# Start-up order of the first expert products and first x transposes on the tensor engine, with the matching order of the first loads

A Trainium2 kernel in raw Bass, reviewed for correctness before it was run.

## The reference

~~~python
import numpy as np
import jax
import jax.numpy as jnp
def _softmax(x, axis=-1):
    return jax.nn.softmax(x, axis=axis)
def _gelu(x):
    return jax.nn.gelu(x, approximate=True)
def _silu(x):
    return jax.nn.silu(x)
def _sigmoid(x):
    return jax.nn.sigmoid(x)
def _layernorm(x, axis=-1, eps=1e-05):
    m = jnp.mean(x, axis=axis, keepdims=True)
    v = jnp.var(x, axis=axis, keepdims=True)
    return (x - m) / jnp.sqrt(v + eps)
def _scatter_add(tgt, idx, src, axis=0):
    return tgt.at[idx].add(src)
def _segment_sum(src, seg, n):
    return jax.ops.segment_sum(src, seg, n)
kernel_name = 'mk_adaln_ffn_d1_seqx_r4_321f85'
def setup_inputs(seed: int=0):
    np.random.seed(seed)
    _w = jnp.asarray
    def _rec_inputs():
        import jax
        import jax.numpy as jnp
        _rk = jax.random.key(seed)
        x = -0.000125 + 0.9999 * jax.random.normal(jax.random.fold_in(_rk, 1), (8, 256, 1024), jnp.float32)
        _lenS = 256 - jax.random.randint(jax.random.fold_in(_rk, 7), (8,), 0, max(1, 256 // 4) + 1, jnp.int32)
        _lenS2 = 256 - jax.random.randint(jax.random.fold_in(_rk, 8), (8,), 0, max(1, 256 // 4) + 1, jnp.int32)
        itok_B_3_7 = jax.random.randint(jax.random.fold_in(_rk, 11), (8,), 3, 8, jnp.int32)
        return (x, itok_B_3_7)
    x, itok_B_3_7 = _rec_inputs()
    def _L0_cond_setup():
        import jax, jax.numpy as jnp
        import numpy as np
        RANK = 16
        ALPHA = 16.0
        SCALING = ALPHA / RANK
        N_ADAPTERS = 8
        IN_F = 1024
        OUT_F = 1024
        BATCH = 4
        SEQ = 512
        key = jax.random.key(seed)
        kx, ka, kb, ki = jax.random.split(key, 4)
        x = jax.random.normal(kx, (BATCH, SEQ, IN_F), dtype=jnp.float32)
        A = jax.random.normal(ka, (N_ADAPTERS, OUT_F, RANK), dtype=jnp.float32) * 0.02
        B = jax.random.normal(kb, (N_ADAPTERS, RANK, IN_F), dtype=jnp.float32) * 0.02
        adapter_ids = jax.random.randint(ki, (BATCH,), 0, N_ADAPTERS, dtype=jnp.int32)
        return {'x': x, 'A': A, 'B': B, 'adapter_ids': adapter_ids}
    _L0_cond_all = _L0_cond_setup()
    _L0_cond_in = {k: v for k, v in _L0_cond_all.items() if k in ('A', 'B')}
    del _L0_cond_all
    def _L0_ffn_setup():
        import jax, jax.numpy as jnp
        import numpy as np
        TOP_K = 2
        key = jax.random.key(seed)
        k1, k2, k3 = jax.random.split(key, 3)
        B, S, H, O, E = (32, 1, 1024, 1024, 8)
        x = jax.random.normal(k1, (B, S, H), dtype=jnp.float32)
        gate_w = jax.random.normal(k2, (H, E), dtype=jnp.float32) * 0.02
        expert_w = jax.random.normal(k3, (E, H, O), dtype=jnp.float32) * 0.02
        return {'x': x, 'gate_w': gate_w, 'expert_w': expert_w}
    _L0_ffn_all = _L0_ffn_setup()
    _L0_ffn_in = {k: v for k, v in _L0_ffn_all.items() if k in ('gate_w', 'expert_w')}
    del _L0_ffn_all
    return {'x': x, 'itok_B_3_7': itok_B_3_7, 'L0_cond_A': _L0_cond_in['A'], 'L0_cond_B': _L0_cond_in['B'], 'L0_ffn_gate_w': _L0_ffn_in['gate_w'], 'L0_ffn_expert_w': _L0_ffn_in['expert_w']}
def reference(x, itok_B_3_7, L0_cond_A, L0_cond_B, L0_ffn_gate_w, L0_ffn_expert_w):
    import jax
    import jax.numpy as jnp
    def _L0_cond_ref(x, A, B, adapter_ids):
        import jax, jax.numpy as jnp
        import numpy as np
        RANK = 16
        ALPHA = 16.0
        SCALING = ALPHA / RANK
        N_ADAPTERS = 8
        IN_F = 1024
        OUT_F = 1024
        BATCH = 4
        SEQ = 512
        B_sel = B[adapter_ids]
        A_sel = A[adapter_ids]
        Bx = jnp.einsum('bni,bri->bnr', x, B_sel)
        out = jnp.einsum('bnr,bor->bno', Bx, A_sel)
        return out * SCALING
    def _L0_ffn_ref(x, gate_w, expert_w):
        import jax, jax.numpy as jnp
        import numpy as np
        TOP_K = 2
        E = expert_w.shape[0]
        gate_logits = jnp.einsum('bsh,he->bse', x, gate_w)
        top_vals, top_idx = jax.lax.top_k(gate_logits, TOP_K)
        probs = jax.nn.softmax(top_vals, axis=-1)
        onehot = jax.nn.one_hot(top_idx, E, dtype=x.dtype)
        w_e = jnp.einsum('bsk,bske->bse', probs, onehot)
        expert_out = jnp.einsum('bsh,eho->bseo', x, expert_w)
        out = jnp.einsum('bseo,bse->bso', expert_out, w_e)
        return out
    x = x + _L0_ffn_ref(_L0_cond_ref(x, L0_cond_A, L0_cond_B, itok_B_3_7), L0_ffn_gate_w, L0_ffn_expert_w)
    return x
_drawn_inputs = setup_inputs
def setup_inputs(seed=0):
    import zlib
    import numpy as np
    out = dict(_drawn_inputs(seed))
    spreads = {}
    factors = {}
    for name, (base, spread) in spreads.items():
        noise = np.random.default_rng([zlib.crc32(name.encode()), seed]).standard_normal(out[name].shape)
        drawn = base * np.exp(spread * noise) if base else spread * noise
        out[name] = jnp.asarray(drawn.astype(out[name].dtype))
    for name, factor in factors.items():
        out[name] = (out[name] * factor).astype(out[name].dtype)
    return out
~~~

## The kernel before

This version passed the check below.

~~~python
from contextlib import ExitStack
import concourse.bass as bass
from concourse import mybir
P = 128
Q = 32
F32 = mybir.dt.float32
I32 = mybir.dt.int32
U32 = mybir.dt.uint32
ALU = mybir.AluOpType
ACT = mybir.ActivationFunctionType
AX_X = mybir.AxisListType.X
TOP = 2
LANES8 = 8
DMA = 16
ROUTE_OPS = 15
GAP_OP = 5
AG_STEPS = 2
LAG = 2
BEGIN = 2
WARM_UP = 7
KEEP_WARM = 2
def adaln_ffn(nc, x, ids, A, B, gate_w, W, out):
    NB, S, D = x.shape
    NA, H, R = A.shape
    E, _, O = W.shape
    J = S // P
    C = D // P
    CG = C // 2
    K = H // P
    HALF = K // 2
    N = 512
    BLOCKS = O // N
    PAIRS = E // 2
    STEPS = BLOCKS * E
    RG = R + E
    BANKS = 4
    QUADS = P // Q
    assert RG <= Q and C % QUADS == 0
    assert NA * R == P and E * R == P and 2 * R == Q and NB == E and E == LANES8 and J == 2 and BLOCKS == 2
    x_dram = x.rearrange("b (p j) i -> p b j i", j=J)
    out_dram = out.rearrange("b (p j) o -> p b j o", j=J)
    A_dram = A.rearrange("a (p k) r -> p a (k r)", k=K)
    W_dram = W.rearrange("e (p k) o -> p e k o", k=K)
    gate_dram = gate_w.rearrange("(p k) e -> p k e", k=K)
    with ExitStack() as ctx:
        def sb(name, shape, dt=F32):
            return ctx.enter_context(nc.sbuf_tensor(name, shape, dt))
        def bank(name, shape):
            return ctx.enter_context(nc.psum_tensor(name, shape, F32))
        def sem(name):
            return ctx.enter_context(nc.semaphore(name))
        ids_sb = sb("ids_sb", [P, NB], I32)
        odd_i = sb("odd_i", [P, NB], I32)
        odd_f = sb("odd_f", [P, NB])
        ident = sb("ident", [P, P])
        count_up = sb("count_up", [P, R])
        other = sb("other", [P, E])
        own = sb("own", [P, NA])
        AG_own = sb("AG_own", [P, NA, E])
        slot_expert = sb("slot_expert", [P, NB, E])
        A_sb = sb("A_sb", [P, NA, K * R])
        A_T = [sb(f"A_T{v}", [P, K, P]) for v in range(2)]
        B_sb = sb("B_sb", [P, D])
        gate_sb = sb("gate_sb", [P, K, E])
        gate_wide = sb("gate_wide", [P, K, Q])
        AG = sb("AG", [P, E])
        AG_T = sb("AG_T", [P, P])
        BG = sb("BG", [P, NA, C, Q])
        BG_now = [sb(f"BG_now{q}", [P, C, Q]) for q in range(2)]
        W_sb = [sb(f"W_sb{n}", [P, HALF, N]) for n in range(4)]
        M_sb = sb("M_sb", [P, BLOCKS * NA, N])
        x_in = [sb(f"x_in{q}", [P, J, D]) for q in range(2)]
        x_keep = sb("x_keep", [P, NB, J, D])
        xT = sb("xT", [P, C, J * P])
        BxT = sb("BxT", [P, J * P])
        Bx = [sb(f"Bx{q}", [P, J, RG]) for q in range(2)]
        top = sb("top", [P, J, LANES8])
        top_no = sb("top_no", [P, J, LANES8], U32)
        top_nof = sb("top_nof", [P, J, TOP])
        gap = sb("gap", [P, J])
        exp_gap = sb("exp_gap", [P, J])
        total = sb("total", [P, J])
        prob = sb("prob", [P, J, TOP])
        hot = sb("hot", [P, J, TOP, E])
        w_e = sb("w_e", [P, J, E])
        G = [sb(f"G{q}", [P, J, E, R]) for q in range(2)]
        GT = sb("GT", [P, NB, J * P])
        GT_now = [sb(f"GT_now{q}", [P, J, P]) for q in range(2)]
        ps_P = bank("ps_P", [P, BANKS, N])
        ps_X = [bank(f"ps_X{g}", [P, N]) for g in range(2)]
        ps_B = [bank(f"ps_B{q}", [P, N]) for q in range(2)]
        BX_AT = J * P
        ps_F = [ps_X, ps_B]
        BG_banks = (ps_P[:, 2, :], ps_P[:, 3, :], ps_B[1], ps_B[0])
        A_landed = sem("A_landed")
        B_landed = sem("B_landed")
        ids_landed = sem("ids_landed")
        gate_landed = sem("gate_landed")
        x_landed = [sem(f"x_landed{q}") for q in range(2)]
        W_landed = [sem(f"W_landed{n}") for n in range(4)]
        W_begun = sem("W_begun")
        zeroed = sem("zeroed")
        own_steps = sem("own_steps")
        consts_made = sem("consts_made")
        A_turned = [sem(f"A_turned{half}") for half in range(2)]
        tables = sem("tables")
        gate_widened = sem("gate_widened")
        AG_T_done = sem("AG_T_done")
        AG_T_copied = sem("AG_T_copied")
        AG_done = sem("AG_done")
        BG_done = sem("BG_done")
        BG_copied = sem("BG_copied")
        xT_done = sem("xT_done")
        xT_copied = [sem(f"xT_copied{g}") for g in range(2)]
        BG_staged = sem("BG_staged")
        BxT_done = sem("BxT_done")
        BxT_copied = sem("BxT_copied")
        x_kept = sem("x_kept")
        Bx_done = sem("Bx_done")
        routed = sem("routed")
        exp_done = sem("exp_done")
        GT_done = sem("GT_done")
        GT_copied = sem("GT_copied")
        GT_staged = sem("GT_staged")
        W_used = sem("W_used")
        slots_freed = sem("slots_freed")
        odd_rows = sem("odd_rows")
        even_rows = sem("even_rows")
        last_wholes = sem("last_wholes")
        F_done = sem("F_done")
        F_added = sem("F_added")
        stored = [sem(f"stored{blk}") for blk in range(2)]
        block = ctx.enter_context(nc.Block())
        def whole(copy, pair, j, odd_adapter):
            blk, i = pair // PAIRS, pair % PAIRS
            n = (2 * pair + (0 if odd_adapter else 1)) % BANKS
            return copy(M_sb[Q * i:Q * i + Q, blk * NA + 2 * j + odd_adapter, :], ps_P[Q * j:Q * j + Q, n, :])
        def first_half(copy, pair, j, odd_adapter):
            blk, i = pair // PAIRS, pair % PAIRS
            n = (2 * pair + (1 if odd_adapter else 0)) % BANKS
            return copy(M_sb[Q * i:Q * i + R, blk * NA + 2 * j + odd_adapter, :], ps_P[Q * j:Q * j + R, n, :])
        def store_tile(engine, b, j):
            columns = slice(N, 2 * N)
            engine.dma_start(out_dram[:, b, j, columns], x_keep[:, b, j, columns]).then_inc(stored[1], DMA)
        def store(engine, b, blk):
            columns = slice(blk * N, (blk + 1) * N)
            engine.dma_start(out_dram[:, bass.ds(b, 1), :, columns].rearrange("p b j n -> p (b j) n"),
                             x_keep[:, bass.ds(b, 1), :, columns].rearrange("p b j n -> p (b j) n")
                             ).then_inc(stored[blk], DMA)
        def turn_A(copy, half, version):
            chunks = slice(half * HALF, (half + 1) * HALF)
            if version == 0:
                copy(A_T[0][:, chunks, :].rearrange("p k (a r) -> p k a r", a=NA),
                     A_sb[:].rearrange("p a (k r) -> p k a r", k=K)[:, chunks]).then_inc(A_turned[half], 1)
            else:
                swapped = A_T[1][:].rearrange("p k (j h r) -> p k j h r", h=2, r=R)
                given = A_sb[:].rearrange("p (j h) (k r) -> p k j h r", h=2, k=K)
                for h in range(2):
                    copy(swapped[:, chunks, :, h, :], given[:, chunks, :, 1 - h, :]).then_inc(A_turned[half], 1)
        @block.sync
        def _(sp):
            def place(trip, q):
                step = trip * 2 + q
                return step & (E - 1), ((step >> (E.bit_length() - 1)) & (BLOCKS - 1)) * N
            def load_W(e, column, q, half):
                n = 2 * q + half
                sp.dma_start(W_sb[n][:],
                             W_dram[:, bass.ds(e, 1), half * HALF:(half + 1) * HALF, bass.ds(column, N)]
                             .rearrange("p e k o -> p (e k) o")).then_inc(W_landed[n], DMA)
            def load_x(b, q):
                sp.dma_start(x_in[q][:], x_dram[:, bass.ds(b, 1)].rearrange("p b j i -> p (b j) i")
                             ).then_inc(x_landed[q], DMA)
            def load_ahead(trip, with_x):
                for q in range(2):
                    e, column = (sp.snap(v) for v in place(trip, q))
                    for half in range(2):
                        sp.wait_ge(W_used, trip * 4 + (2 * q + half - 3))
                        sp.sem_inc(slots_freed, 1)
                        load_W(e, column, q, half)
                    if with_x:
                        b = trip * 2 + q
                        sp.wait_ge(x_kept, b - 1)
                        sp.sem_inc(slots_freed, 1)
                        sp.wait_ge(xT_done, b * (2 * J) - 2 * J)
                        sp.sem_inc(slots_freed, 1)
                        load_x(b, q)
            sp.dma_start(A_sb[:], A_dram).then_inc(A_landed, DMA)
            sp.dma_start(W_sb[0][:, 0:BEGIN, :], W_dram[:, 0, 0:BEGIN, 0:N]).then_inc(W_begun, DMA)
            sp.dma_start(W_sb[0][:, BEGIN:, :], W_dram[:, 0, BEGIN:HALF, 0:N]).then_inc(W_landed[0], DMA)
            load_W(0, 0, 0, 1)
            sp.dma_start(B_sb[:], B.rearrange("a r i -> (a r) i")).then_inc(B_landed, DMA)
            load_x(0, 0)
            load_W(1, 0, 1, 0)
            load_W(1, 0, 1, 1)
            load_x(1, 1)
            with sp.Fori(1, PAIRS) as trip:
                load_ahead(trip, True)
            with sp.Fori(PAIRS, STEPS // 2) as trip:
                load_ahead(trip, False)
            for first, end, blk in ((NB - LAG - 2, NB, 0), (NB, 2 * NB - 2, 1)):
                with sp.Fori(first, end) as u:
                    sp.wait_ge(F_added, u * J + J)
                    sp.sem_inc(slots_freed, 1)
                    store(sp, u - blk * NB, blk)
            for b in range(NB - 2, NB):
                for j in range(J):
                    sp.wait_ge(F_added, (NB + b) * J + j + 1)
                    store_tile(sp, b, j)
            sp.wait_ge(stored[0], NB * DMA)
            sp.wait_ge(stored[1], (NB - 2 + 2 * J) * DMA)
        @block.gpsimd
        def _(pool):
            nc.gpsimd.memset(ident[:], 0.0).then_inc(zeroed, 1)
            pool.wait_ge(zeroed, 1)
            nc.gpsimd.affine_select(out=ident[:], in_=ident[:], compare_op=ALU.not_equal, fill=1.0, base=0,
                                    pattern=[[-1, P]], channel_multiplier=1).then_inc(consts_made, 1)
            nc.gpsimd.iota(count_up[:], pattern=[[1, R]], base=0, channel_multiplier=0,
                           allow_small_or_imprecise_dtypes=True).then_inc(consts_made, 1)
            for half, value in enumerate((1.0, -1.0)):
                nc.gpsimd.memset(other[:].rearrange("p (i h) -> p i h", h=2)[:, :, half], value).then_inc(consts_made, 1)
            nc.gpsimd.memset(own[:], 1.0).then_inc(own_steps, 1)
            pool.wait_ge(own_steps, 1)
            nc.gpsimd.affine_select(out=own[:], in_=own[:], compare_op=ALU.is_ge, fill=0.0, base=0,
                                    pattern=[[-R, NA]], channel_multiplier=1).then_inc(own_steps, 1)
            pool.wait_ge(own_steps, 2)
            nc.gpsimd.affine_select(out=own[:], in_=own[:], compare_op=ALU.is_ge, fill=0.0, base=R - 1,
                                    pattern=[[R, NA]], channel_multiplier=-1).then_inc(own_steps, 1)
            nc.gpsimd.memset(gate_wide[:], 0.0).then_inc(zeroed, 1)
            nc.gpsimd.memset(BG[:, :, :, RG:], 0.0).then_inc(zeroed, 1)
            pool.wait_ge(zeroed, 3)
            pool.wait_ge(gate_landed, DMA)
            nc.gpsimd.tensor_copy(gate_wide[:, :, 0:E], gate_sb[:]).then_inc(gate_widened, 1)
            def stage_BG(b, q):
                a = pool.value_load(ids_sb[0:1, bass.ds(b, 1)], min_val=0, max_val=NA - 1)
                nc.gpsimd.tensor_copy(BG_now[q][:].rearrange("p c n -> p (c n)"),
                                      BG[:, bass.ds(a, 1), :, :].rearrange("p b c n -> p (b c n)")).then_inc(BG_staged, 1)
            def keep_x(trip, q):
                pool.wait_ge(x_landed[q], trip * DMA + DMA)
                nc.gpsimd.tensor_copy(x_keep[:, bass.ds(trip * 2 + q, 1), :, :].rearrange("p b j i -> p (b j) i"),
                                      x_in[q][:]).then_inc(x_kept, 1)
            pool.wait_ge(ids_landed, DMA)
            pool.wait_ge(BG_copied, 2 * len(BG_banks))
            for q in range(2):
                stage_BG(q, q)
                keep_x(0, q)
            with pool.Fori(1, NB // 2) as trip:
                for q in range(2):
                    pool.wait_ge(BxT_done, trip * 2 + (q - 1))
                    stage_BG(trip * 2 + q, q)
                    keep_x(trip, q)
        @block.scalar
        def _(act):
            act.dma_start(gate_sb[:], gate_dram).then_inc(gate_landed, DMA)
            act.dma_start(ids_sb[:], ids.rearrange("(a b) -> a b", a=1).to_broadcast([P, NB])).then_inc(ids_landed, DMA)
            def copy_BG():
                for n, ps in enumerate(BG_banks):
                    act.wait_ge(BG_done, n + 1)
                    v = ps[:, 0:2 * (P + NA * E)].rearrange("p (c n) -> p c n", c=2)
                    nc.scalar.copy(BG[:, :, 2 * n:2 * n + 2, 0:R],
                                   v[:, :, 0:P].rearrange("p c (a r) -> p a c r", a=NA)).then_inc(BG_copied, 1)
                    nc.scalar.copy(BG[:, :, 2 * n:2 * n + 2, R:RG],
                                   v[:, :, P:].rearrange("p c (a e) -> p a c e", a=NA)).then_inc(BG_copied, 1)
            def copy_xT(b, j):
                act.wait_ge(xT_done, (b * J + j) * 2 + 1)
                nc.scalar.copy(xT[:, 0:CG, j * P:(j + 1) * P],
                               ps_X[0][:].rearrange("p (c t) -> p c t", c=CG)).then_inc(xT_copied[0], 1)
            def odd_adapters(pair, part):
                if part is whole:
                    act.wait_ge(W_used, 4 * pair + 4)
                else:
                    act.wait_ge(odd_rows, 2 * pair + 1)
                    act.wait_ge(even_rows, 2 * pair + 1)
                for j in range(PAIRS):
                    last = part(nc.scalar.copy, pair, j, 1)
                last.then_inc(odd_rows, 1)
            def odd_adapters_after(step):
                if step >= 1:
                    odd_adapters((step - 1) // 2, whole if step % 2 else first_half)
            def copy_GT(b):
                act.wait_ge(GT_done, b + 1)
                nc.scalar.copy(GT[:, b, :], ps_B[b % 2][:, 0:J * P]).then_inc(GT_copied, 1)
            def exps(b):
                act.wait_ge(routed, b * ROUTE_OPS + GAP_OP)
                nc.scalar.activation(exp_gap[:], gap[:], ACT.Exp).then_inc(exp_done, 1)
            def copy_BxT(b):
                act.wait_ge(BxT_done, b + 1)
                nc.scalar.copy(BxT[:], ps_B[b % 2][:, 0:J * P]).then_inc(BxT_copied, 1)
            def stage_GT(u):
                if u >= 2:
                    act.wait_ge(F_done, (u - 1) * J)
                nc.scalar.copy(GT_now[u % 2][:].rearrange("p j t -> p (j t)"), GT[:, u % NB, :]).then_inc(GT_staged, 1)
            act.wait_ge(A_landed, DMA)
            turn_A(nc.scalar.copy, 1, 0)
            turn_A(nc.scalar.copy, 1, 1)
            act.wait_ge(AG_T_done, 1)
            nc.scalar.copy(AG_T[:], ps_B[1][:, 0:P]).then_inc(AG_T_copied, 1)
            copy_BG()
            for b in range(NB):
                if b:
                    copy_BxT(b - 1)
                copy_xT(b, 0)
                if b:
                    exps(b - 1)
                odd_adapters_after(b)
                copy_xT(b, 1)
                if b:
                    copy_GT(b - 1)
            copy_BxT(NB - 1)
            odd_adapters_after(E)
            exps(NB - 1)
            for step in range(E + 1, STEPS - 1):
                odd_adapters_after(step)
                if step == E + 1:
                    copy_GT(NB - 1)
                    act.wait_ge(GT_copied, NB)
                u = step - E - LAG
                if u + 1 >= 0:
                    stage_GT(u + 1)
                if u - 1 >= 0:
                    act.wait_ge(F_added, u * J)
                    store(act, u - 1, 0)
            pair = STEPS // 2 - 1
            act.wait_ge(W_used, 4 * pair + 2)
            for j in range(PAIRS):
                last = whole(nc.scalar.copy, pair, j, 1)
            last.then_inc(odd_rows, 1)
            stage_GT(NB - LAG)
            act.wait_ge(W_used, 4 * pair + 4)
            for j in range(1, PAIRS):
                whole(nc.scalar.copy, pair, j, 0).then_inc(last_wholes, 1)
            act.wait_ge(odd_rows, 2 * pair + 1)
            for j in range(1, PAIRS):
                first_half(nc.scalar.copy, pair, j, 1)
            stage_GT(NB - LAG + 1)
            act.wait_ge(last_wholes, PAIRS - 1)
            for j in range(2, PAIRS):
                last = first_half(nc.scalar.copy, pair, j, 0)
            last.then_inc(odd_rows, 1)
            for u in range(NB, 2 * NB):
                stage_GT(u)
        @block.vector
        def _(dve):
            done = [0]
            def table_step(ins):
                done[0] += 1
                ins.then_inc(tables, 1)
                dve.wait_ge(tables, done[0])
            dve.wait_ge(A_landed, DMA)
            for version in range(2):
                turn_A(nc.vector.tensor_copy, 0, version)
            dve.wait_ge(own_steps, 3)
            dve.wait_ge(AG_done, 1)
            parts = ps_B[0][:, 0:P].rearrange("p (n m) -> p m n", n=QUADS)
            table_step(nc.vector.tensor_reduce(AG[:], parts[:, 0:E, :], AX_X, ALU.add))
            table_step(nc.vector.tensor_tensor(AG_own[:], AG[:].unsqueeze(1).to_broadcast([P, NA, E]),
                                              own[:].unsqueeze(2).to_broadcast([P, NA, E]), ALU.mult))
            assert done[0] == AG_STEPS
            dve.wait_ge(consts_made, 4)
            dve.wait_ge(ids_landed, DMA)
            table_step(nc.vector.tensor_scalar(odd_i[:], ids_sb[:], 1, None, ALU.bitwise_and))
            table_step(nc.vector.tensor_copy(odd_f[:], odd_i[:]))
            table_step(nc.vector.tensor_tensor(slot_expert[:], odd_f[:].unsqueeze(2).to_broadcast([P, NB, E]),
                                              other[:].unsqueeze(1).to_broadcast([P, NB, E]), ALU.mult))
            table_step(nc.vector.tensor_tensor(slot_expert[:], slot_expert[:],
                                              count_up[:, 0:E].unsqueeze(1).to_broadcast([P, NB, E]), ALU.add))
            def copy_xT(b, j):
                dve.wait_ge(xT_done, (b * J + j) * 2 + 2)
                nc.vector.tensor_copy(xT[:, CG:, j * P:(j + 1) * P],
                                      ps_X[1][:].rearrange("p (c t) -> p c t", c=CG)).then_inc(xT_copied[1], 1)
            def route(b):
                q = b % 2
                n = [0]
                def step(ins):
                    n[0] += 1
                    ins.then_inc(routed, 1)
                def steps_done():
                    dve.wait_ge(routed, b * ROUTE_OPS + n[0])
                dve.wait_ge(Bx_done, b + 1)
                parts = ps_B[q][:, BX_AT:].rearrange("p (j n m) -> p j m n", j=J, n=QUADS)
                step(nc.vector.tensor_reduce(Bx[q][:], parts[:, :, 0:RG, :], AX_X, ALU.add))
                steps_done()
                step(nc.vector.memset(total[:], 1.0))
                for j in range(J):
                    step(nc.vector.max(top[:, j, :], Bx[q][:, j, R:RG]))
                steps_done()
                step(nc.vector.tensor_tensor(gap[:], top[:, :, 1], top[:, :, 0], ALU.subtract))
                for j in range(J):
                    step(nc.vector.max_index(top_no[:, j, :], top[:, j, :], Bx[q][:, j, R:RG]))
                steps_done()
                step(nc.vector.tensor_copy(top_nof[:], top_no[:, :, 0:TOP]))
                steps_done()
                hot_jk = hot[:].rearrange("p j k e -> p (j k) e")
                step(nc.vector.tensor_tensor(hot_jk,
                                             slot_expert[:, b, :].unsqueeze(1).to_broadcast([P, J * TOP, E]),
                                             top_nof[:].rearrange("p j k -> p (j k)").unsqueeze(2)
                                             .to_broadcast([P, J * TOP, E]), ALU.is_equal))
                dve.wait_ge(exp_done, b + 1)
                step(nc.vector.tensor_tensor(total[:], total[:], exp_gap[:], ALU.add))
                steps_done()
                step(nc.vector.reciprocal(prob[:, :, 0], total[:]))
                steps_done()
                step(nc.vector.tensor_tensor(prob[:, :, 1], prob[:, :, 0], exp_gap[:], ALU.mult))
                steps_done()
                step(nc.vector.tensor_tensor(hot_jk, hot_jk, prob[:].rearrange("p j k -> p (j k)").unsqueeze(2)
                                             .to_broadcast([P, J * TOP, E]), ALU.mult))
                steps_done()
                step(nc.vector.tensor_tensor(w_e[:], hot[:, :, 0, :], hot[:, :, 1, :], ALU.add))
                steps_done()
                for j in range(J):
                    last = nc.vector.tensor_tensor(G[q][:, j, :, :],
                                                   Bx[q][:, j, 0:R].unsqueeze(1).to_broadcast([P, E, R]),
                                                   w_e[:, j, :].unsqueeze(2).to_broadcast([P, E, R]), ALU.mult)
                step(last)
                assert n[0] == ROUTE_OPS
            def even_adapters(pair, part):
                if part is whole:
                    dve.wait_ge(W_used, 4 * pair + 4)
                else:
                    dve.wait_ge(even_rows, 2 * pair + 1)
                    dve.wait_ge(odd_rows, 2 * pair + 1)
                for j in range(PAIRS):
                    last = part(nc.vector.tensor_copy, pair, j, 0)
                last.then_inc(even_rows, 1)
            def even_adapters_after(step):
                if step >= 1:
                    even_adapters((step - 1) // 2, whole if step % 2 else first_half)
            def add(u, q, blk):
                b = u - blk * NB
                for j in range(J):
                    dve.wait_ge(F_done, u * J + (j + 1))
                    v = x_keep[:, bass.ds(b, 1), j, blk * N:(blk + 1) * N].rearrange("p b n -> p (b n)")
                    nc.vector.tensor_tensor(v, v, ps_F[q][j][:], ALU.add).then_inc(F_added, 1)
            for b in range(NB):
                copy_xT(b, 0)
                if b:
                    route(b - 1)
                even_adapters_after(b)
                copy_xT(b, 1)
            even_adapters_after(E)
            route(NB - 1)
            dve.wait_ge(x_kept, NB)
            for step in range(E + 1, STEPS - 1):
                even_adapters_after(step)
                if step - E >= LAG:
                    add(step - E - LAG, step % 2, 0)
            last_pair = STEPS // 2 - 1
            dve.wait_ge(W_used, 2 * STEPS)
            whole(nc.vector.tensor_copy, last_pair, 0, 0).then_inc(even_rows, 1)
            dve.wait_ge(odd_rows, 2 * last_pair + 1)
            first_half(nc.vector.tensor_copy, last_pair, 0, 1)
            dve.wait_ge(last_wholes, 1)
            dve.wait_ge(even_rows, 2 * last_pair + 1)
            for j in range(2):
                last = first_half(nc.vector.tensor_copy, last_pair, j, 0)
            last.then_inc(even_rows, 1)
            add(NB - LAG - 1, (NB - LAG - 1) % 2, 0)
            for u in range(NB - LAG, NB):
                add(u, u % 2, 0)
            with dve.Fori(PAIRS, 2 * PAIRS) as trip:
                for q in range(2):
                    add(trip * 2 + q, q, 1)
        @block.tensor
        def _(pe):
            def experts_product(trip, q, half, waits):
                step = trip * 2 + q
                n = 2 * q + half
                out_bank = ps_P[:, bass.ds((trip & 1) * 2 + q, 1), :].rearrange("p b n -> p (b n)")
                if waits and (q, half) == (0, 0):
                    pe.wait_ge(odd_rows, trip * 2 - 2)
                    pe.wait_ge(even_rows, trip * 2 - 2)
                first = isinstance(step, int) and step == 0 and half == 0
                if not first:
                    pe.wait_ge(W_landed[n], trip * DMA + DMA)
                for k in range(HALF):
                    if first and k == BEGIN:
                        pe.wait_ge(W_landed[n], DMA)
                    kk = half * HALF + k
                    last = nc.tensor.matmul(out_bank, A_T[q][:, kk, :], W_sb[n][:, k, :],
                                            start=(kk == 0), stop=(kk == K - 1))
                last.then_inc(W_used, 1)
            def x_transposes(trip, q, j):
                b = trip * 2 + q
                if j == 0:
                    pe.wait_ge(x_landed[q], trip * DMA + DMA)
                for g in range(2):
                    if not (isinstance(b, int) and b == 0 and j == 0):
                        pe.wait_ge(xT_copied[g], b * J + j)
                    for c in range(CG):
                        cc = g * CG + c
                        last = nc.tensor.transpose(ps_X[g][:, c * P:(c + 1) * P],
                                                   x_in[q][:, j, cc * P:(cc + 1) * P], ident[:])
                    last.then_inc(xT_done, 1)
            def BxT_product(trip, q):
                b = trip * 2 + q
                pe.wait_ge(BG_staged, b + 1)
                for g in range(2):
                    pe.wait_ge(xT_copied[g], b * J + J)
                if not (isinstance(trip, int) and trip == 0):
                    pe.wait_ge(GT_copied, b - 1)
                for c in range(C):
                    n = c % QUADS
                    last = nc.tensor.matmul(ps_B[q][n * Q:(n + 1) * Q, 0:J * P], BG_now[q][:, c, :], xT[:, c, :],
                                            start=(c < QUADS), stop=(c >= C - QUADS), tile_position=(0, n * Q))
                last.then_inc(BxT_done, 1)
            def Bx_transposes(b, q):
                pe.wait_ge(BxT_copied, b + 1)
                for j in range(J):
                    last = nc.tensor.transpose(ps_B[q][:, BX_AT + j * P:BX_AT + (j + 1) * P],
                                               BxT[:, j * P:(j + 1) * P], ident[:])
                last.then_inc(Bx_done, 1)
            def g_transposes(b, q):
                pe.wait_ge(routed, b * ROUTE_OPS + ROUTE_OPS)
                for j in range(J):
                    last = nc.tensor.transpose(ps_B[q][:, j * P:(j + 1) * P],
                                               G[q][:, j, :, :].rearrange("p e r -> p (e r)"), ident[:])
                last.then_inc(GT_done, 1)
            def x_step(trip, q, first):
                experts = (trip, 1) if q == 0 else (trip + 1, 0)
                x_transposes(trip, q, 0)
                if not first:
                    Bx_transposes(trip * 2 + (q - 1), 1 - q)
                experts_product(*experts, 0, not (isinstance(trip, int) and trip == 0))
                x_transposes(trip, q, 1)
                experts_product(*experts, 1, False)
                if not first:
                    g_transposes(trip * 2 + (q - 1), 1 - q)
                BxT_product(trip, q)
            def final(trip, q, blk, waits):
                u = trip * 2 + q
                a = pe.value_load(ids_sb[0:1, bass.ds(u - blk * NB, 1)], min_val=0, max_val=NA - 1)
                pe.wait_ge(GT_staged, u + 1)
                for j in range(J):
                    if waits:
                        pe.wait_ge(F_added, u * J + (j + 1 - 2 * J))
                    nc.tensor.matmul(ps_F[q][j][:], GT_now[q][:, j, :],
                                     M_sb[:, bass.ds(a + blk * NA, 1), :].rearrange("p b n -> p (b n)"),
                                     start=True, stop=True).then_inc(F_done, 1)
            def warm(products):
                for _ in range(products):
                    nc.tensor.matmul(ps_X[0][:, 0:P], ident[:], ident[:], start=True, stop=True)
            pe.wait_ge(consts_made, 1)
            warm(WARM_UP)
            pe.wait_ge(gate_widened, 1)
            for k in range(K):
                if k % HALF == 0:
                    pe.wait_ge(A_turned[k // HALF], 1)
                n = k % QUADS
                last = nc.tensor.matmul(ps_B[1][n * Q:(n + 1) * Q, 0:P], gate_wide[:, k, :], A_T[0][:, k, :],
                                        start=(k < QUADS), stop=(k >= K - QUADS), tile_position=(0, n * Q))
            last.then_inc(AG_T_done, 1)
            warm(KEEP_WARM)
            pe.wait_ge(AG_T_copied, 1)
            nc.tensor.transpose(ps_B[0][:, 0:P], AG_T[:], ident[:]).then_inc(AG_done, 1)
            pe.wait_ge(W_begun, DMA)
            for half in range(2):
                experts_product(0, 0, half, False)
            pe.wait_ge(B_landed, DMA)
            pe.wait_ge(tables, AG_STEPS)
            for n, ps in enumerate(BG_banks):
                for c in range(2):
                    chunk = B_sb[:, (2 * n + c) * P:(2 * n + c + 1) * P]
                    at = c * (P + NA * E)
                    nc.tensor.transpose(ps[:, at:at + P], chunk, ident[:])
                    last = nc.tensor.matmul(ps[:, at + P:at + P + NA * E], chunk,
                                            AG_own[:].rearrange("p a e -> p (a e)"), start=True, stop=True)
                last.then_inc(BG_done, 1)
            for half in range(2):
                pe.wait_ge(A_turned[half], 3)
            for q in range(2):
                x_step(0, q, q == 0)
            with pe.Fori(1, PAIRS) as trip:
                for q in range(2):
                    x_step(trip, q, False)
            experts_product(PAIRS, 1, 0, True)
            Bx_transposes(NB - 1, 1)
            experts_product(PAIRS, 1, 1, True)
            def block1_trip(trip, final_waits):
                for q in range(2):
                    experts_product(trip, q, 0, True)
                    if not final_waits and q == 0:
                        g_transposes(NB - 1, 1)
                    experts_product(trip, q, 1, True)
                    final(trip - (PAIRS + LAG // 2), q, 0, final_waits)
            pe.wait_ge(ids_landed, DMA)
            block1_trip(PAIRS + 1, False)
            with pe.Fori(PAIRS + 2, 2 * PAIRS) as trip:
                block1_trip(trip, True)
            for q in range(2):
                final(PAIRS - 1, q, 0, True)
            pe.wait_ge(odd_rows, STEPS)
            pe.wait_ge(even_rows, STEPS)
            for q in range(2):
                final(PAIRS, q, 1, True)
            with pe.Fori(PAIRS + 1, 2 * PAIRS) as trip:
                for q in range(2):
                    final(trip, q, 1, True)
def kernel(x, itok_B_3_7, L0_cond_A, L0_cond_B, L0_ffn_gate_w, L0_ffn_expert_w):
    import numpy as np
    import concourse.bacc as bacc
    from concourse.bass_utils import run_bass_kernel_spmd
    nc = bacc.Bacc("TRN2", target_bir_lowering=False, num_devices=1)
    given = {"x": x, "ids": itok_B_3_7, "A": L0_cond_A, "B": L0_cond_B, "gate_w": L0_ffn_gate_w,
             "W": L0_ffn_expert_w}
    arrays, args = {}, []
    for name, a in given.items():
        a = np.ascontiguousarray(a)
        arrays[f"{name}_dram"] = a
        args.append(nc.dram_tensor(f"{name}_dram", a.shape, mybir.dt.from_np(a.dtype), kind="ExternalInput").ap())
    result = nc.dram_tensor("out_dram", arrays["x_dram"].shape, F32, kind="ExternalOutput").ap()
    adaln_ffn(nc, *args, result)
    r = run_bass_kernel_spmd(nc, [arrays], core_ids=[0])
    return r.results[0]["out_dram"]
~~~

## The change

The change reorders the first trip so that the tensor engine has expert work to do while the first block of x is still arriving. The sync queue loads the first half of expert 1's weights ahead of x block 0, and a dedicated `first_x_step` runs that product before the first transposes. `experts_product` gains a chunk range, so half a product can be split around other work. The range replaces the special case for step 0, and in the first step it gives the copies out of `ps_X` time to run under two matmuls between the two groups of transposes. `x_step` loses its `first` flag because only later blocks use it now.

~~~diff
--- before.py
+++ after.py
@@ -188,10 +188,10 @@
             sp.dma_start(W_sb[0][:, 0:BEGIN, :], W_dram[:, 0, 0:BEGIN, 0:N]).then_inc(W_begun, DMA)
             sp.dma_start(W_sb[0][:, BEGIN:, :], W_dram[:, 0, BEGIN:HALF, 0:N]).then_inc(W_landed[0], DMA)
             load_W(0, 0, 0, 1)
             sp.dma_start(B_sb[:], B.rearrange("a r i -> (a r) i")).then_inc(B_landed, DMA)
+            load_W(1, 0, 1, 0)
             load_x(0, 0)
-            load_W(1, 0, 1, 0)
             load_W(1, 0, 1, 1)
             load_x(1, 1)
             with sp.Fori(1, PAIRS) as trip:
                 load_ahead(trip, True)
@@ -460,25 +460,22 @@
                 for q in range(2):
                     add(trip * 2 + q, q, 1)
         @block.tensor
         def _(pe):
-            def experts_product(trip, q, half, waits):
-                step = trip * 2 + q
+            def experts_product(trip, q, half, waits, begin=0, end=HALF):
                 n = 2 * q + half
                 out_bank = ps_P[:, bass.ds((trip & 1) * 2 + q, 1), :].rearrange("p b n -> p (b n)")
                 if waits and (q, half) == (0, 0):
                     pe.wait_ge(odd_rows, trip * 2 - 2)
                     pe.wait_ge(even_rows, trip * 2 - 2)
-                first = isinstance(step, int) and step == 0 and half == 0
-                if not first:
+                if end == HALF:
                     pe.wait_ge(W_landed[n], trip * DMA + DMA)
-                for k in range(HALF):
-                    if first and k == BEGIN:
-                        pe.wait_ge(W_landed[n], DMA)
+                for k in range(begin, end):
                     kk = half * HALF + k
                     last = nc.tensor.matmul(out_bank, A_T[q][:, kk, :], W_sb[n][:, k, :],
                                             start=(kk == 0), stop=(kk == K - 1))
-                last.then_inc(W_used, 1)
+                if end == HALF:
+                    last.then_inc(W_used, 1)
             def x_transposes(trip, q, j):
                 b = trip * 2 + q
                 if j == 0:
                     pe.wait_ge(x_landed[q], trip * DMA + DMA)
@@ -513,19 +510,25 @@
                 for j in range(J):
                     last = nc.tensor.transpose(ps_B[q][:, j * P:(j + 1) * P],
                                                G[q][:, j, :, :].rearrange("p e r -> p (e r)"), ident[:])
                 last.then_inc(GT_done, 1)
-            def x_step(trip, q, first):
+            def x_step(trip, q):
                 experts = (trip, 1) if q == 0 else (trip + 1, 0)
                 x_transposes(trip, q, 0)
-                if not first:
-                    Bx_transposes(trip * 2 + (q - 1), 1 - q)
+                Bx_transposes(trip * 2 + (q - 1), 1 - q)
                 experts_product(*experts, 0, not (isinstance(trip, int) and trip == 0))
                 x_transposes(trip, q, 1)
                 experts_product(*experts, 1, False)
-                if not first:
-                    g_transposes(trip * 2 + (q - 1), 1 - q)
+                g_transposes(trip * 2 + (q - 1), 1 - q)
                 BxT_product(trip, q)
+            def first_x_step():
+                experts_product(0, 1, 0, False)
+                x_transposes(0, 0, 0)
+                pe.wait_ge(W_landed[3], DMA)
+                experts_product(0, 1, 1, False, 0, BEGIN)
+                x_transposes(0, 0, 1)
+                experts_product(0, 1, 1, False, BEGIN, HALF)
+                BxT_product(0, 0)
             def final(trip, q, blk, waits):
                 u = trip * 2 + q
                 a = pe.value_load(ids_sb[0:1, bass.ds(u - blk * NB, 1)], min_val=0, max_val=NA - 1)
                 pe.wait_ge(GT_staged, u + 1)
@@ -551,10 +554,11 @@
             warm(KEEP_WARM)
             pe.wait_ge(AG_T_copied, 1)
             nc.tensor.transpose(ps_B[0][:, 0:P], AG_T[:], ident[:]).then_inc(AG_done, 1)
             pe.wait_ge(W_begun, DMA)
-            for half in range(2):
-                experts_product(0, 0, half, False)
+            experts_product(0, 0, 0, False, 0, BEGIN)
+            experts_product(0, 0, 0, False, BEGIN, HALF)
+            experts_product(0, 0, 1, False)
             pe.wait_ge(B_landed, DMA)
             pe.wait_ge(tables, AG_STEPS)
             for n, ps in enumerate(BG_banks):
                 for c in range(2):
@@ -565,13 +569,13 @@
                                             AG_own[:].rearrange("p a e -> p (a e)"), start=True, stop=True)
                 last.then_inc(BG_done, 1)
             for half in range(2):
                 pe.wait_ge(A_turned[half], 3)
-            for q in range(2):
-                x_step(0, q, q == 0)
+            first_x_step()
+            x_step(0, 1)
             with pe.Fori(1, PAIRS) as trip:
                 for q in range(2):
-                    x_step(trip, q, False)
+                    x_step(trip, q)
             experts_product(PAIRS, 1, 0, True)
             Bx_transposes(NB - 1, 1)
             experts_product(PAIRS, 1, 1, True)
             def block1_trip(trip, final_waits):
~~~

## The check

The check is the build for the chip, then a run in the instruction-level simulator with its race detector on. The run must end, and the outputs must be finite and agree with the reference within bounds. The ways it can end:

A. it passes
B. a data race: two accesses to the same memory (SBUF, PSUM or DRAM) that nothing orders, a PSUM bank conflict among them
C. a semaphore race: a wait that different increments can meet, or an increment or clear that is not ordered with a wait and can change what the wait sees
D. deadlock or hang: instructions wait on each other for ever, whether the build finds the cycle, the simulator stops, or the run times out
E. NaN or inf turns up in an output or on the way
F. wrong values: finite, but they differ from the reference by more than the check allows
G. a read of memory that was never written or still holds another tile's data, or an access out of bounds
H. the build refuses the kernel: no space, an operand or instruction that the hardware rules do not allow, or a check of the builder such as low-precision accumulation
I. the chip stops the program with an error

## The review, before the run

The greatest risk is in the new partial calls of `experts_product`, since both the wait and the increment now hang on `end == HALF`. Here K = 8, HALF = 4 and BEGIN = 2.

**Waits on weights.**
- Call (0,0,0) over 0..2 takes no `W_landed` wait. It reads only `W_sb[0][:, 0:2]`, which `pe.wait_ge(W_begun, DMA)` covers.
- Call (0,0,0) over 2..4 waits `W_landed[0] >= 16` before chunk 2, as the old `k == BEGIN` branch did.
- Call (0,0,1) waits `W_landed[1] >= 16`.
- Call (0,1,1) over 0..2 would be unguarded, but `pe.wait_ge(W_landed[3], DMA)` stands directly before it. The second part repeats the same wait harmlessly.

**W_used counts.** Partial calls that end at `BEGIN` do not increment. Steps (0,0) and (0,1) still give 1, 2, 3 and 4 in the order of slots 0 to 3. SP's trip 1 waits for 1, 2, 3 and 4 before it refills slots 0 to 3. Count 4 comes on the matmul of chunk 7 of (0,1), so slot 3 is not overwritten early. ACT and DVE wait for `4 * pair + 4`, which is 4 for pair 0 and means that banks 0 and 1 are complete. The total remains 32, which meets `2 * STEPS`.

**Accumulation.** `start=(kk == 0)` and `stop=(kk == K - 1)` use kk, so a split call neither restarts nor closes a group. The group of (0,1) in `ps_P` bank 1 stays open over both x transposes, which write only `ps_X[0]` and `ps_X[1]`. The Trainium skill's page "PSUM — Partial Sum Buffer" says a starting matmul clears written-bits only within its own bank and quadrants, so bank 1 keeps its bits.

**PSUM reuse.**
- Bank 1 is not among `BG_banks` (`ps_P` 2 and 3, `ps_B[1]`, `ps_B[0]`), so running (0,1) earlier cannot meet ACT's `copy_BG`.
- The next product, (1,0), writes bank 2 with `waits` False, and ACT reads bank 2 in `copy_BG`. What orders them is `BxT_product(0, 0)`: it waits `BG_staged >= 1`, and pool stages only after `BG_copied` reaches 8. That call still ends `first_x_step`, ahead of `x_step(0, 1)`.
- The same chain protects `ps_B[0]`, and `ps_B[1]` for the later product.
- `x_transposes(0, 0, 1)` still waits `xT_copied[g] >= 1` before it overwrites `ps_X`.

**x buffers.** `x_transposes(0, 0, 0)` keeps its own `x_landed[0] >= 16` wait. The refill of `x_in[0]` at b = 2 waits `x_kept >= 1` and `xT_done >= 4`, which is all four transpose groups of block 0. `xT` for block 1 is written after `xT_done` 5 or 6; those transposes follow `BxT_product(0, 0)` in the PE's order.

**Stationary operands.** `A_T[0]` is covered by the `A_turned >= 1` waits before the gate product. `A_T[1]` is covered by `pe.wait_ge(A_turned[half], 3)`, which still precedes `first_x_step`. The three increments are one for version 0 and two for version 1.

**Deadlock.** The moved `load_W(1, 0, 1, 0)` and its neighbours in SP's prologue have no waits, so `W_landed[2]`, `x_landed[0]` and `W_landed[3]` all arrive without the PE. The PE then waits for `xT_copied`, which ACT and DVE give after `xT_done` 1 and 2. ACT reaches `copy_xT` after `copy_BG`, whose `BG_done` increments come earlier in the PE's stream. No cycle appears.

**Semaphore races.** Each load semaphore has one DMA in flight at a time: a refill of a weight slot follows a PE wait on the previous value through `W_used`, and a refill of `x_in` follows the waits on the previous value through `x_kept` and `xT_done`. Swapping two loads with different semaphores and destinations adds no mixed increment.

**Removed flag.** The old first step skipped `Bx_transposes` and `g_transposes`; the new one omits them. `x_step(0, 1)` calls them for block 0, as before. All calls match the new signature, and no use of the deleted `step` is left in `experts_product`. Shapes, dtypes and order of summation are unchanged.

The place that deserves the least trust is the unguarded partial call of (0,1,1), which is safe only through the explicit wait above it. That wait is there, with the right slot (n = 3) and value.

Chances: A 95%, B 1.5%, C 0.7%, D 1%, E 0.2%, F 0.6%, G 0.5%, H 0.4%, I 0.1%.

Forecast: A.

## The result

The version passed the check.

## Why

This is the only run of the changed kernel shown, and it passed. The kernel before passed the same check. No variant with a part left out was run, so the slips named below are derived from the code and marked "not run".

**The unguarded first part of a split product.** `experts_product` now waits for weights only under `if end == HALF:`. The two calls that end at `BEGIN` are therefore covered from outside.
- For (0, 0, 0) the cover is `pe.wait_ge(W_begun, DMA)`. It belongs to the DMA that fills exactly `W_sb[0][:, 0:BEGIN, :]`, and the call reads chunks 0 and 1.
- For (0, 1, 1) the cover is `pe.wait_ge(W_landed[3], DMA)` in `first_x_step`. Slot 3 is n = 2·1 + 1, and one whole-slot DMA fills it.
- Without that second line, chunks 0 and 1 of slot 3 would be read with nothing ordering them after the DMA (not run).

**The count of `W_used`.** The increment sits under the same condition, so trip 0 still gives 1, 2, 3 and 4 for slots 0 to 3. SP's wait, `trip * 4 + (2 * q + half - 3)`, is 1, 2, 3 and 4 in trip 1.
- An increment on every call would give 1 after only two chunks of slot 0, and SP could refill the slot while chunks 2 and 3 were still to be read.
- It would also give 4 at the end of (0, 1, 0), so the wait for 4 in ACT and DVE would no longer show that bank 1 is complete. For pair 0 their earlier waits, ACT's in `copy_BxT(0)` and DVE's for `xT_done` 6, are met after (0, 1) in the PE's order and would still hold those reads back (both not run).

**The accumulation group across other work.** The flags use `kk`, which runs 0 to 7 over both halves, so the parts of (0, 1, 1) are kk = 4, 5 and then 6, 7, with only the last one stopping the group. Flags tied to `begin` would have restarted the sum (not run). The transposes in between write only `ps_X[0]` and `ps_X[1]`, while the open group is in bank 1 of `ps_P`.

**PSUM shared with the table products.** Bank 1 is not in `BG_banks`, so the earlier start of (0, 1) meets none of ACT's reads in `copy_BG`. Product (1, 0) does write bank 2, with `waits` False. It comes after `BxT_product(0, 0)`, whose wait on `BG_staged` follows the pool's `pool.wait_ge(BG_copied, 2 * len(BG_banks))`. Placing (1, 0) ahead of that call would remove this chain; between the second group of transposes and that call, what would remain is the wait on `xT_copied[0]`, which ACT gives after `copy_BG` in its own stream (not run).

**Stationary operands.** Product (0, 1) uses `A_T[1]`. The waits `pe.wait_ge(A_turned[half], 3)` stand before `first_x_step()`, and 3 is one increment for version 0 plus two for version 1.

**The swapped loads.** The two loads have different destinations and semaphores, and the SP prologue has no waits. Their order can change when the PE proceeds but not what it reads. It now matches the order of use on the PE: slot 2, x block 0, slot 3.

**The second group of transposes.** It still waits `pe.wait_ge(xT_copied[g], b * J + j)`, which is 1, before it overwrites `ps_X`. The matmuls of the first part run ahead of this wait and need neither copy.

The evidence does not settle whether the new order is faster. No times are shown.

## On a chip

The pass says nothing about whether the moved load and the split product shorten the start on a chip, and no timing is shown. The Trainium skill's page "DMA: Bandwidth & Descriptors" says DMAs share the same 16 engines and need not complete in issue order, so slot 2 landing before x block 0 is likely but not promised; by the code, correctness rests on the separate semaphores, not on that order.

## The review in hindsight

The forecast was right. The step that decided it was treating `end == HALF` as the guard of both the wait and the increment. The review then went through every call that lacks the guard: it found `W_begun` for the first, and the explicit `W_landed[3]` wait with the right slot and value for the second.

The count of `W_used` as 1 to 4 against SP's refill waits closed the other half of that risk. The review also followed product (1, 0) into bank 2, where `waits` is False, and found the long chain through `BG_staged` and `BG_copied`. A look at PSUM names alone would have left that open.

No real flaw stands out. The statement that the PE's order protects `xT` of block 1 is brief, but it holds: `xT_done` 5 and 6 are attached to transposes issued after the matmuls of `BxT_product(0, 0)`.

## What to carry to other kernels

When a helper gains a range so that its work can be split, list every call and check separately which ones still wait, which ones still increment, and what covers those that do neither. Recount the increments against each waiter's threshold, and check that the start and stop flags use the index of the whole group and not of the part. When work moves earlier on one engine, find for each PSUM bank it writes the wait that keeps it behind the bank's last reader, even if that wait sits in another helper.
